# Moving one late low-part split of the second hidden layer from the Pool engine to the Vector engine in the closing slots

A Trainium2 kernel in raw Bass, reviewed for correctness before it was run.

## The reference

~~~python
import numpy as np
import jax
import jax.numpy as jnp
def _softmax(x, axis=-1):
    return jax.nn.softmax(x, axis=axis)
def _gelu(x):
    return jax.nn.gelu(x, approximate=True)
def _silu(x):
    return jax.nn.silu(x)
def _sigmoid(x):
    return jax.nn.sigmoid(x)
def _layernorm(x, axis=-1, eps=1e-05):
    m = jnp.mean(x, axis=axis, keepdims=True)
    v = jnp.var(x, axis=axis, keepdims=True)
    return (x - m) / jnp.sqrt(v + eps)
def _scatter_add(tgt, idx, src, axis=0):
    return tgt.at[idx].add(src)
def _segment_sum(src, seg, n):
    return jax.ops.segment_sum(src, seg, n)
kernel_name = 'mk_metaformer_d1_conv_nchw256_r2_0886f8'
def setup_inputs(seed: int=0):
    np.random.seed(seed)
    _w = jnp.asarray
    def _rec_inputs():
        import jax
        import jax.numpy as jnp
        _gk = jax.random.key(seed)
        x = -0.0003929 + 0.9999 * jax.random.normal(jax.random.fold_in(_gk, 1), (16, 128, 32, 32), jnp.float32)
        return x
    x = _rec_inputs()
    def _L0_conv_setup():
        import jax, jax.numpy as jnp
        import numpy as np
        NUM_HEADS = 8
        HEAD_DIM = 32
        LATENT = NUM_HEADS * HEAD_DIM
        IN_CH = 128
        key = jax.random.key(seed)
        k1, k2, k3, k4 = jax.random.split(key, 4)
        b, c, h, w = (16, IN_CH, 32, 32)
        net = jax.random.normal(k1, (b, c, h, w), dtype=jnp.float32)
        w_qkv = jax.random.normal(k2, (3 * LATENT, c), dtype=jnp.float32) / np.sqrt(c)
        w_out = jax.random.normal(k3, (c, LATENT), dtype=jnp.float32) / np.sqrt(LATENT)
        b_out = jax.random.normal(k4, (c,), dtype=jnp.float32) * 0.01
        return {'net': net, 'w_qkv': w_qkv, 'w_out': w_out, 'b_out': b_out}
    _L0_conv_all = _L0_conv_setup()
    _L0_conv_in = {k: v for k, v in _L0_conv_all.items() if k in ('w_qkv', 'w_out', 'b_out')}
    del _L0_conv_all
    def _L0_ffn_setup():
        import jax, jax.numpy as jnp
        import numpy as np
        BN_EPS = 0.001
        def _bn(h, g, b, m, v):
            return g * (h - m) * jax.lax.rsqrt(v + BN_EPS) + b
        key = jax.random.key(seed)
        ks = jax.random.split(key, 8)
        B, F, Df = (128, 32, 128)
        E, H, D = (8, 128, 128)
        s1 = 1.0 / np.sqrt(Df)
        s2 = 1.0 / np.sqrt(H)
        return {'x': jax.random.normal(ks[0], (B, F, Df), jnp.float32), 'Wr': jax.random.normal(ks[1], (Df, E), jnp.float32) * s1, 'br': jnp.zeros((E,), jnp.float32), 'W1': jax.random.normal(ks[2], (E, Df, H), jnp.float32) * s1, 'b1': jnp.zeros((E, H), jnp.float32), 'g1': jnp.ones((E, H), jnp.float32), 'be1': jnp.zeros((E, H), jnp.float32), 'm1': jnp.zeros((E, H), jnp.float32), 'v1': jnp.ones((E, H), jnp.float32), 'W2': jax.random.normal(ks[3], (E, H, H), jnp.float32) * s2, 'b2': jnp.zeros((E, H), jnp.float32), 'g2': jnp.ones((E, H), jnp.float32), 'be2': jnp.zeros((E, H), jnp.float32), 'm2': jnp.zeros((E, H), jnp.float32), 'v2': jnp.ones((E, H), jnp.float32), 'Wo': jax.random.normal(ks[4], (E, H, D), jnp.float32) * s2, 'bo': jnp.zeros((E, D), jnp.float32)}
    _L0_ffn_all = _L0_ffn_setup()
    _L0_ffn_in = {k: v for k, v in _L0_ffn_all.items() if k in ('Wr', 'br', 'W1', 'b1', 'g1', 'be1', 'm1', 'v1', 'W2', 'b2', 'g2', 'be2', 'm2', 'v2', 'Wo', 'bo')}
    del _L0_ffn_all
    return {'x': x, 'L0_conv_w_qkv': _L0_conv_in['w_qkv'], 'L0_conv_w_out': _L0_conv_in['w_out'], 'L0_conv_b_out': _L0_conv_in['b_out'], 'L0_ffn_Wr': _L0_ffn_in['Wr'], 'L0_ffn_br': _L0_ffn_in['br'], 'L0_ffn_W1': _L0_ffn_in['W1'], 'L0_ffn_b1': _L0_ffn_in['b1'], 'L0_ffn_g1': _L0_ffn_in['g1'], 'L0_ffn_be1': _L0_ffn_in['be1'], 'L0_ffn_m1': _L0_ffn_in['m1'], 'L0_ffn_v1': _L0_ffn_in['v1'], 'L0_ffn_W2': _L0_ffn_in['W2'], 'L0_ffn_b2': _L0_ffn_in['b2'], 'L0_ffn_g2': _L0_ffn_in['g2'], 'L0_ffn_be2': _L0_ffn_in['be2'], 'L0_ffn_m2': _L0_ffn_in['m2'], 'L0_ffn_v2': _L0_ffn_in['v2'], 'L0_ffn_Wo': _L0_ffn_in['Wo'], 'L0_ffn_bo': _L0_ffn_in['bo']}
def reference(x, L0_conv_w_qkv, L0_conv_w_out, L0_conv_b_out, L0_ffn_Wr, L0_ffn_br, L0_ffn_W1, L0_ffn_b1, L0_ffn_g1, L0_ffn_be1, L0_ffn_m1, L0_ffn_v1, L0_ffn_W2, L0_ffn_b2, L0_ffn_g2, L0_ffn_be2, L0_ffn_m2, L0_ffn_v2, L0_ffn_Wo, L0_ffn_bo):
    import jax
    import jax.numpy as jnp
    def _L0_conv_ref(net, w_qkv, w_out, b_out):
        import jax, jax.numpy as jnp
        import numpy as np
        NUM_HEADS = 8
        HEAD_DIM = 32
        LATENT = NUM_HEADS * HEAD_DIM
        IN_CH = 128
        b, c, h, w = net.shape
        n = h * w
        qkv = jnp.einsum('bchw,oc->bohw', net, w_qkv).reshape(b, 3, NUM_HEADS, HEAD_DIM, n)
        q, k, v = (qkv[:, 0], qkv[:, 1], qkv[:, 2])
        k = jax.nn.softmax(k, axis=-1)
        context = jnp.einsum('bhdn,bhen->bhde', k, v)
        out = jnp.einsum('bhde,bhdn->bhen', context, q)
        out = out.reshape(b, LATENT, h, w)
        out = jnp.einsum('blhw,cl->bchw', out, w_out) + b_out[None, :, None, None]
        return out
    def _L0_ffn_ref(x, Wr, br, W1, b1, g1, be1, m1, v1, W2, b2, g2, be2, m2, v2, Wo, bo):
        import jax, jax.numpy as jnp
        import numpy as np
        BN_EPS = 0.001
        def _bn(h, g, b, m, v):
            return g * (h - m) * jax.lax.rsqrt(v + BN_EPS) + b
        feat = jnp.mean(x, axis=0)
        w = jax.nn.softmax(feat @ Wr + br, axis=-1)
        h = jnp.einsum('bfd,edh->bfeh', x, W1) + b1
        h = jax.nn.relu(_bn(h, g1, be1, m1, v1))
        h = jnp.einsum('bfeh,ehk->bfek', h, W2) + b2
        h = jax.nn.relu(_bn(h, g2, be2, m2, v2))
        y = jnp.einsum('bfeh,ehd->bfed', h, Wo) + bo
        return jnp.einsum('bfed,fe->bfd', y, w)
    def _gn(v, G=32, eps=1e-05):
        B_, C_, H_, W_ = v.shape
        g = v.reshape(B_, G, C_ // G, H_, W_)
        m = jnp.mean(g, axis=(2, 3, 4), keepdims=True)
        s = jnp.var(g, axis=(2, 3, 4), keepdims=True)
        return ((g - m) / jnp.sqrt(s + eps)).reshape(v.shape)
    def _ln_c(v, eps=1e-06):
        m = jnp.mean(v, axis=1, keepdims=True)
        s = jnp.var(v, axis=1, keepdims=True)
        return (v - m) / jnp.sqrt(s + eps)
    def _ln_t(v, eps=1e-05):
        m = jnp.mean(v, axis=-1, keepdims=True)
        s = jnp.var(v, axis=-1, keepdims=True)
        return (v - m) / jnp.sqrt(s + eps)
    def _to_tokens(v):
        B_, C_, H_, W_ = v.shape
        return v.reshape(B_, C_, H_ * W_).transpose(0, 2, 1)
    def _from_tokens(t, like):
        B_, C_, H_, W_ = like.shape
        return t.transpose(0, 2, 1).reshape(B_, C_, H_, W_)
    x = x + _L0_conv_ref(_ln_c(x), L0_conv_w_qkv, L0_conv_w_out, L0_conv_b_out)
    t = _to_tokens(x)
    t = t + _L0_ffn_ref(_ln_t(t), L0_ffn_Wr, L0_ffn_br, L0_ffn_W1, L0_ffn_b1, L0_ffn_g1, L0_ffn_be1, L0_ffn_m1, L0_ffn_v1, L0_ffn_W2, L0_ffn_b2, L0_ffn_g2, L0_ffn_be2, L0_ffn_m2, L0_ffn_v2, L0_ffn_Wo, L0_ffn_bo)
    x = _from_tokens(t, x)
    return x
_drawn_inputs = setup_inputs
def setup_inputs(seed=0):
    import zlib
    import numpy as np
    out = dict(_drawn_inputs(seed))
    spreads = {'L0_ffn_br': (0.0, 0.305),
     'L0_ffn_b1': (0.0, 0.482),
     'L0_ffn_g1': (1.0, 0.2),
     'L0_ffn_be1': (0.0, 0.5),
     'L0_ffn_m1': (0.0, 0.474),
     'L0_ffn_v1': (1.0, 0.6),
     'L0_ffn_b2': (0.0, 0.349),
     'L0_ffn_g2': (1.0, 0.2),
     'L0_ffn_be2': (0.0, 0.369),
     'L0_ffn_m2': (0.0, 0.357),
     'L0_ffn_v2': (1.0, 0.6),
     'L0_ffn_bo': (0.0, 0.1)}
    factors = {'L0_conv_b_out': 6.122}
    for name, (base, spread) in spreads.items():
        noise = np.random.default_rng([zlib.crc32(name.encode()), seed]).standard_normal(out[name].shape)
        drawn = base * np.exp(spread * noise) if base else spread * noise
        out[name] = jnp.asarray(drawn.astype(out[name].dtype))
    for name, factor in factors.items():
        out[name] = (out[name] * factor).astype(out[name].dtype)
    return out
~~~

## The kernel before

This version passed the check below.

Parts that the change does not touch are left out, as marked.

~~~python
from contextlib import ExitStack
import numpy as np
import concourse.bass as bass
from concourse import mybir
F32 = mybir.dt.float32
F32R = mybir.dt.float32r
ALU = mybir.AluOpType
ACT = mybir.ActivationFunctionType
AX = mybir.AxisListType
IMAGES, C, SIDE = 16, 128, 32
PIXELS = SIDE * SIDE
CHUNKS = PIXELS // 128
HEADS, HEAD_DIM = 8, 32
LATENT = HEADS * HEAD_DIM
EXPERTS, HIDDEN = 8, 128
BANK = 512
LN_C_EPS, LN_T_EPS, BN_EPS = 1e-6, 1e-5, 1e-3
G1, V1, B1, M1, BE1, G2, V2, B2, M2, BE2 = range(10)
S1, T1, S2 = range(3)
MINUS_HALF, BN_EPS_K, ONE_C, MINUS_ONE = range(4)
CONSTANTS = {MINUS_HALF: -0.5, BN_EPS_K: BN_EPS, ONE_C: 1.0 / C, MINUS_ONE: -1.0}
TWO_MEAN, DIFFERENCE, SQUARES, BETWEEN, MINUS_MEAN, WITHIN, VARIANCE = range(7)
SHIFT, RSTD = range(2)
OF_X, OF_X1 = slice(0, 1), slice(1, 2)
def wait(engine, semaphore, count):
    if not isinstance(count, int) or count > 0:
        engine.wait_ge(semaphore, count)
def at(t, n):
    return isinstance(t, int) and t == n
def metaformer_kernel(nc, x, w_qkv, w_out, b_out, Wr, br, W1, W2, Wo, small, bo, ident_in, heads_in, out):
    SLOTS = IMAGES * EXPERTS
    L3_LAG = 4
    RING = 4
    BRIDGED = 6
    EARLY = 3
    ROUTER_AT = 24
    LAST_PIECES = [slice(0, BANK), slice(BANK, BANK + 256), slice(BANK + 256, PIXELS)]
    CONSTANTS_SET = 9 + len(CONSTANTS)
    x1_dram = nc.dram_tensor("x1_scratch", [IMAGES, C, PIXELS], F32, kind="Internal").ap()
    rows_dram = nc.dram_tensor("rows_scratch", [IMAGES + 4, 1, 3 * PIXELS], F32, kind="Internal").ap()
    route_dram = nc.dram_tensor("route_scratch", [EXPERTS, PIXELS], F32, kind="Internal").ap()
    with ExitStack() as ctx:
        def sb(name, shape, dt=F32):
            return ctx.enter_context(nc.sbuf_tensor(name, shape, dt))
        def sem(name):
            return ctx.enter_context(nc.semaphore(name))
        psum = ctx.enter_context(nc.psum_tensor("psum", [128, 8, BANK], F32))
# ... lines 48 to 151 left out
        SHARED = IMAGES - 4
        def scalar_share(image):
            return 4 if isinstance(image, int) and image >= SHARED else 2
        def in_count(u, r):
            return 4 * u - 4 * r + 16
# ... lines 157 to 177 left out
        feat_most = sb("feat_most", [C, PIXELS])
        h2w = [w_raw[:, p].rearrange("p e h -> p (e h)") for p in range(3)] + [feat_most[:]]
        h2_hi = [sb(f"h2_hi{p}", [HIDDEN, PIXELS], F32R) for p in range(2)] + xn_hi
        h2_lo = [sb(f"h2_lo{p}", [HIDDEN, PIXELS], F32R) for p in range(2)] + xn_lo
        x_in = [route_all[:, 6], route_all[:, 7], z2_early[0], z2_early[1]]
        x_tokens = [xT[:], as_tokens(4), xs_in[1][:].rearrange("p (n c) -> p n c", c=C), as_tokens(5)]
        x1_tokens = [x1T[:], w_raw[:, 2]]
        last_tokens, spare_norm = as_tokens(5), as_tokens(4)
        def rstd_rows(t):
            return xs_in[0][:] if isinstance(t, int) and t < 4 else w_raw[:, 0].rearrange("p e h -> p (e h)")
        by_head = feat_most[:].rearrange("p (j n) -> p j n", j=2)
        woutT = xs_in[0][:, 0:LATENT]
# ... lines 190 to 205 left out
        part_done = sem("part_done")
        h2w_done, h2_hi_done, h2_lo_done = sem("h2w_done"), sem("h2_hi_done"), sem("h2_lo_done")
        last_done, last_low_done = sem("last_done"), sem("last_low_done")
        xs_hi_done, xs_lo_done, x1_biased, out_done = sem("xs_hi_done"), sem("xs_lo_done"), sem("x1_biased"), sem("out_done")
        def slots(engine, slot, begin=BRIDGED):
            period = 2 * EXPERTS
            first = L3_LAG + EXPERTS
            for s in range(begin, first):
                slot(s, s, s // EXPERTS)
            trips = (SLOTS - first) // period - 1
            with engine.Fori(0, trips) as i:
                for k in range(first, first + period):
                    slot(period * i + k, k % period, 2 * i + k // EXPERTS)
            for s in range(first + trips * period, SLOTS + L3_LAG):
                slot(s, s % period, s // EXPERTS)
        def exists(s):
            return not isinstance(s, int) or 0 <= s < SLOTS
        block = ctx.enter_context(nc.Block())
        @block.sync
        def _(sp):
# ... lines 226 to 246 left out
            def step(t, r, s, n, a, c, f, d):
# ... lines 248 to 250 left out
                if a:
                    sp.wait_ge(rows_stored[p], stored_count(t, p))
                    wait(sp, x_scaled, t)
                    if at(t, 0):
                        sp.wait_ge(by_head_done, 1)
                    if not isinstance(t, int):
                        sp.wait_ge(w_split, 2)
                    sp.dma_start(rstd_rows(t), rows_dram[t, 0:1, PIXELS:2 * PIXELS].to_broadcast([128, PIXELS])).then_inc(r_loaded, 16)
                if not isinstance(t, int) or t >= 2:
                    sp.wait_ge(x1_stored[p], 8 * t - 8 * p)
                if not isinstance(t, int) or t + 4 < IMAGES:
                    sp.wait_ge(xn_lo_done, t + 1)
                    wait(sp, y_moved, t)
# ... lines 264 to 270 left out
                if at(t, IMAGES - 1):
# ... lines 272 to 274 left out
                    sp.dma_start(xs_in[1][:], x1_dram[1]).then_inc(xs_loaded[1], 16)
                if not isinstance(t, int) or t >= 2:
                    sp.wait_ge(x1t_done, t - 1)
                sp.dma_start(x_res[p][:], x[t]).then_inc(res_loaded[p], 16)
# ... lines 279 to 327 left out
        def _(pe):
            def step(t, r, s, n, a, c, f, d):
# ... lines 330 to 344 left out
                if f:
                    pe.wait_ge(x1_done, t - 1)
                    turn(p_chan, lambda n: x_res[p][:, 128 * n:128 * (n + 1)]).then_inc(x1t_done, 1)
                if s and not at(t, 0):
                    turn_x(t + 3, (r + 3) % 4, 2 * t + 1)
                if at(t, IMAGES - 1):
# ... lines 351 to 410 left out
            def turn_rows(t, k, bank):
                pe.wait_ge(ln_done, t + 3)
                wait(pe, rows_moved, t + 1)
                if bank is p_e and not at(t, -1):
                    pe.wait_ge(e_moved, 4 * t + 4)
                pe.transpose(bank[0:3 * CHUNKS, 384:512],
# ... lines 417 to 446 left out
            def k_half(t, p, j):
                half = slice(128 * j, 128 * (j + 1))
                if j == 0:
# ... lines 450 to 453 left out
                    else:
                        pe.wait_ge(xn_lo_done, t + 1)
                        pe.wait_ge(copy1_done, min(t + 3, IMAGES) if isinstance(t, int) else t + 3)
                if at(t, 0) and j == 1:
                    pe.wait_ge(by_head_moved, 1)
                for n in range(2):
                    px = slice(BANK * n, BANK * (n + 1))
                    if at(t, 0) and (j, n) == (0, 1):
                        pe.wait_ge(xn_lo_done, 1)
                    for w, xs in ((wkT_hi, xn_hi), (wkT_lo, xn_hi), (wkT_hi, xn_lo)):
                        mm = pe.matmul(k_out[j][:, px], w[:, half], xs[p][:, px],
                                       start=w is wkT_hi and xs is xn_hi, stop=xs is xn_lo)
                    mm.then_inc(k_done, 1)
            def turn_e(t, i):
# ... lines 468 to 478 left out
            def add_g(t, r, i):
                pe.wait_ge(e_moved, 4 * t + i + 1)
                if at(t, 0) and i == 0:
                    pe.wait_ge(bo_full_done, 1)
                for n in range(2):
# ... lines 484 to 488 left out
            def layer(dst, which, e, hi, lo, first, last):
                for w, part in ((w_hi, hi), (w_lo, hi), (w_hi, lo)):
                    for n in range(2):
                        px = slice(BANK * n, BANK * (n + 1))
                        mm = pe.matmul(dst[:, px], w[:, which, e, :], part[:, px],
                                       start=first and w is w_hi and part is hi, stop=last and part is lo, skip_group_check=True)
                return mm
            def router_product(first, source, column, start, stop):
# ... lines 497 to 504 left out
            def half_layer1(dst, s, n):
                px = slice(BANK * n, BANK * (n + 1))
                for w, part in ((w_hi, xs_hi[0]), (w_lo, xs_hi[0]), (w_hi, xs_lo[0])):
                    mm = pe.matmul(dst[:, px], w[:, 0, s, :], part[:, px], start=w is w_hi and part is xs_hi[0],
                                   stop=part is xs_lo[0], skip_group_check=True)
                return mm
            def half_layer2(n):
                px = slice(BANK * n, BANK * (n + 1))
                for w, part in ((w_hi, h1_hi[0]), (w_lo, h1_hi[0]), (w_hi, h1_lo[0])):
                    mm = pe.matmul(z2[:, px], w[:, 1, 0, :], part[:, px], start=w is w_hi and part is h1_hi[0],
                                   stop=part is h1_lo[0], skip_group_check=True)
                return mm
# ... lines 517 to 524 left out
            def layer2(s, k):
                pe.wait_ge(h1_lo_done, s + 1)
                if isinstance(s, int) and s <= EARLY:
                    wait(pe, z2_moved, s)
                elif at(s, EARLY + 1):
                    pe.wait_ge(h2w_done, EARLY)
                elif not at(s, SLOTS - 1):
                    pe.wait_ge(h2w_done, s)
                layer(z1[(k + 1) % 2] if at(s, SLOTS - 1) else z2, 1, k % EXPERTS, h1_hi[k % 2], h1_lo[k % 2],
                      True, True).then_inc(l2_done, 1)
            def layer3(s, k, image):
                e, r = (k - L3_LAG) % EXPERTS, (k - L3_LAG) % RING
                if not at(s, SLOTS - 1 + L3_LAG):
                    pe.wait_ge(h2_lo_done, s - L3_LAG + 1)
                if isinstance(s, int) and s == L3_LAG:
                    pe.wait_ge(bias_moved, 1)
                elif e == 0:
                    pe.wait_ge(out_done, image)
                if isinstance(s, int) and s == SLOTS - 1 + L3_LAG:
                    for n in range(2):
                        px = slice(BANK * n, BANK * (n + 1))
                        pe.wait_ge(last_low_done, n + 1)
                        for w, part in ((w_hi, h2_hi), (w_lo, h2_hi), (w_hi, h2_lo)):
                            mm = pe.matmul(y[:, px], w[:, 2, e, :], part[r][:, px], start=False, stop=part is h2_lo,
                                           skip_group_check=True)
                        mm.then_inc(l3_done, 1)
                else:
                    layer(y, 2, e, h2_hi[r], h2_lo[r], e == 0, e == EXPERTS - 1).then_inc(l3_done, 1)
            pe.wait_ge(const_set, 1)
            keep_running(6)
# ... lines 555 to 645 left out
            def slot(s, k, image):
                if exists(s):
                    layer1(s, k, image)
                if exists(s - 1):
                    layer2(s - 1, k - 1)
                if exists(s - L3_LAG):
                    layer3(s, k, image)
            slots(pe, slot, BRIDGED + 1)
        @block.scalar
        def _(act):
# ... lines 656 to 658 left out
            def step(t, r, s, n, a, c, f, d):
# ... lines 660 to 683 left out
                move_e(t, r, 1)
                if s and not at(t, 0):
                    copy_x(t + 3, (r + 3) % 4)
                if at(t, IMAGES - 1):
# ... lines 688 to 691 left out
                if at(t, IMAGES - 2):
                    first_xs_high(0)
                if a and not at(t, 0):
                    high_part(t, (r + 1) % 4, q)
                if not late:
                    move_e(t, r, 2)
                if at(t, IMAGES - 1):
# ... lines 699 to 713 left out
                if at(t, 2):
                    act.wait_ge(scaled, 2)
                    expert_weights_high(1)
                if d and not at(t, IMAGES - 1):
                    norm2_high(t - 3, r, x1_tokens[q], xn2T)
            def copy_x(u, k, src=p_k):
# ... lines 720 to 737 left out
            def move_rows(index, q, bank):
                act.wait_ge(rows_turned, index + 1)
                if not isinstance(index, int) or index >= 2:
                    act.wait_ge(rows_stored[q], stored_count(index, q) - 16)
                nc.scalar.activation(rows_out[q][:], bank[0:3 * CHUNKS, 384:512], ACT.Identity,
# ... lines 743 to 775 left out
            def h2_high(s, k):
                r = k % RING
                if at(s, SLOTS - 1):
                    for n in range(2):
                        px = slice(BANK * n, BANK * (n + 1))
                        act.wait_ge(h2w_done, SLOTS + n)
                        act.wait_ge(l3_done, SLOTS - RING)
                        nc.scalar.copy(h2_hi[r][:, px], h2w[r][:, px]).then_inc(h2_hi_done, 1)
                    return
                act.wait_ge(h2w_done, s + 2 if at(s, EARLY - 1) else s + 1)
                wait(act, l3_done, s - RING + 1)
                nc.scalar.copy(h2_hi[r][:], h2w[r]).then_inc(h2_hi_done, 1)
            act.dma_start(ident[:], ident_in).then_inc(ident_loaded, 16)
            act.dma_start(small_sb[:], small).then_inc(small_loaded, 16)
# ... lines 790 to 842 left out
            def slot(s, k, image):
                if exists(s) and not at(s, BRIDGED):
                    h1_high(s, k)
                if exists(s - 2):
                    h2_high(s - 2, k - 2)
                if k % EXPERTS == 4 and exists(s + EXPERTS):
                    p = 1 - k // EXPERTS
                    act.wait_ge(xs_made, image + 2)
# ... lines 851 to 854 left out
        def _(dve):
            flat = [w_raw[:, k].rearrange("p e h -> p (e h)") for k in range(3)]
            def step(t, r, s, n, a, c, f, d):
# ... lines 858 to 881 left out
                if at(t, 1):
                    scale_weights(1)
                if n and not at(t, 1):
                    statistics(t, slice(0 if n else 1, 2 if d else 1))
                if at(t, 0):
# ... lines 887 to 889 left out
                if c:
                    dve.wait_ge(m_hi_done, t)
                    nc.vector.tensor_tensor(mT_lo[:], p_g[:, 256:384], mT_hi[:].bitcast(F32), ALU.subtract).then_inc(m_lo_done, 1)
                if at(t, 1):
                    statistics(t, OF_X)
# ... lines 895 to 903 left out
                if a:
                    dve.wait_ge(xn_hi_done, t + 2)
                    nc.vector.tensor_tensor(xn_lo[q][:], x_in[(r + 1) % 4], xn_hi[q][:].bitcast(F32), ALU.subtract).then_inc(xn_lo_done, 1)
                if s:
                    halves(0, x_tokens[(r + 3) % 4], t + 3)
# ... lines 909 to 925 left out
            def centre(k, n, order):
# ... lines 927 to 930 left out
                return nc.vector.tensor_tensor(wqkv_sb[:, k:k + n, :], wqkv_sb[:, k:k + n, :],
                                               w_mean[:, k:k + n].unsqueeze(2).to_broadcast([128, n, C]), ALU.subtract)
            def scale_weights(k):
                dve.wait_ge(expert_w, 6 * 16)
# ... lines 935 to 943 left out
            def statistics(t, ks):
# ... lines 945 to 950 left out
                nc.vector.tensor_tensor(o[:, TWO_MEAN], h[:, :, :, 1], h[:, :, :, 4], ALU.add)
                nc.vector.tensor_tensor(o[:, DIFFERENCE], h[:, :, :, 1], h[:, :, :, 4], ALU.subtract)
                nc.vector.tensor_tensor(o[:, SQUARES], h[:, :, :, 2], h[:, :, :, 5], ALU.add).then_inc(sums_done, 1)
                dve.wait_ge(sums_done, t + 3)
# ... lines 955 to 969 left out
            def h1_low(s, k, src=None):
                r = k % 2
                dve.wait_ge(h1_hi_done, s + 1)
                nc.vector.scalar_tensor_tensor(out=h1_lo[r][:], in0=z1[r] if src is None else src, scalar=0.0, in1=h1_hi[r][:].bitcast(F32),
                                               op0=ALU.max, op1=ALU.subtract).then_inc(h1_lo_done, 1)
            def weigh(s, k):
                e = k % EXPERTS
                z, weights = z2, route_all[:, e, :]
                if isinstance(s, int) and s < EARLY:
                    dve.wait_ge(z2_moved, s + 1)
                    z = z2_early[s]
                else:
                    dve.wait_ge(l2_done, s + 1)
                    if at(s, SLOTS - 1):
                        z = z1[(k + 1) % 2]
                if at(s, 0) or at(s, 1):
                    dve.wait_ge(spread, s + 1)
                    weights = (p_late, p_k)[s]
                elif isinstance(s, int) and s < EXPERTS + 2:
                    dve.wait_ge(route_loaded[e], 16)
                wait(dve, h2_hi_done, s - RING + 1)
                wait(dve, h2_lo_done, s - RING + 1)
                pieces = (slice(0, BANK), slice(BANK, PIXELS)) if at(s, SLOTS - 1) else (slice(0, PIXELS),)
                for px in pieces:
                    nc.vector.scalar_tensor_tensor(out=h2w[k % RING][:, px], in0=z[:, px], scalar=minus_t2[:, e:e + 1], in1=weights[:, px],
                                                   op0=ALU.max, op1=ALU.mult).then_inc(h2w_done, 1)
            def finish(b, p):
# ... lines 997 to 1011 left out
            dve.wait_ge(wk_hi_done, 1)
            nc.vector.tensor_tensor(wkT_lo[:], p_chan[:, 0:LATENT], wkT_hi[:].bitcast(F32), ALU.subtract).then_inc(wk_moved, 1)
            scale_first(0)
            scale_first(1)
            dve.wait_ge(xn0_hi_done, 1)
            nc.vector.tensor_tensor(xn_lo[0][:, 0:BANK], x_in[0][:, 0:BANK], xn_hi[0][:, 0:BANK].bitcast(F32),
                                    ALU.subtract).then_inc(xn0_lo_done, 1)
            dve.wait_ge(xn_hi_done, 1)
            nc.vector.tensor_tensor(xn_lo[0][:, BANK:PIXELS], x_in[0][:, BANK:PIXELS], xn_hi[0][:, BANK:PIXELS].bitcast(F32),
                                    ALU.subtract).then_inc(xn_lo_done, 1)
            halves(0, x_tokens[1], 1)
            statistics(-1, OF_X)
            rounds(dve, step)
            halves_part(1, x1T, IMAGES - 2, 0, CHUNKS).then_inc(stats_done[1], 1)
            dve.wait_ge(exp_done, 2 * IMAGES)
            nc.vector.reciprocal(rsum[:], sums[1][:]).then_inc(rsum_done, 1)
            dve.wait_ge(rsum_done, IMAGES)
            dve.wait_ge(y_done, IMAGES)
            dve.wait_ge(m_done, IMAGES - 1)
            for j in range(2):
                ins = nc.vector.tensor_scalar(y_sb[:, j, :], p_g[:, 128 * j:128 * (j + 1)], rsum[:, j:j + 1], None, ALU.mult)
            ins.then_inc(y_moved, 1)
            statistics(IMAGES + 1, OF_X1)
            dve.wait_ge(m_hi_done, IMAGES)
            nc.vector.tensor_tensor(mT_lo[:], p_g[:, 256:384], mT_hi[:].bitcast(F32), ALU.subtract).then_inc(m_lo_done, 1)
            dve.wait_ge(mx_done, IMAGES)
            dve.wait_ge(res_loaded[1], 8 * IMAGES)
            nc.vector.scalar_tensor_tensor(out=x_res[1][:], in0=p_chan, scalar=bout_sb[:, 0:1], in1=x_res[1][:],
                                           op0=ALU.add, op1=ALU.add).then_inc(x1_done, 1)
            h1_low(1, 1, p_k)
            halves(1, last_tokens, IMAGES - 1)
            statistics(IMAGES + 2, OF_X1)
            h1_low(2, 2)
            def by_pixel(columns):
                return columns.rearrange("p (c j x) -> p j c x", c=2, j=4)
            def by_chunk(tile):
                return tile.rearrange("p (j c) e -> p j c e", j=4)
            def factor(k):
                return norms[:, k, RSTD, 1, :].rearrange("p (j c) -> p j c", j=4).unsqueeze(3).to_broadcast([128, 4, 2, EXPERTS])
            dve.wait_ge(shares_turned, 1)
            dve.wait_ge(ln_done, IMAGES + 4)
            nc.vector.tensor_tensor(by_chunk(terms_sum[:, 0]), by_pixel(p_chan[:, BANK:BANK + 256])[:, :, :, 0:EXPERTS], factor(1), ALU.mult)
            dve.wait_ge(shares_turned, 2)
            nc.vector.tensor_tensor(by_chunk(terms_sum[:, 1]), by_pixel(p_chan[:, 0:256])[:, :, :, 0:EXPERTS],
                                    by_chunk(br_sb[:].unsqueeze(1).to_broadcast([128, CHUNKS, EXPERTS])), ALU.add).then_inc(part_done, 1)
            dve.wait_ge(part_done, 2)
            nc.vector.tensor_tensor(terms_sum[:, 0], terms_sum[:, 0], terms_sum[:, 1], ALU.add)
            dve.wait_ge(ln_done, IMAGES + 5)
            nc.vector.tensor_tensor(by_chunk(terms_sum[:, 2]), by_pixel(p_chan[:, BANK:BANK + 256])[:, :, :, EXPERTS:2 * EXPERTS],
                                    factor(2), ALU.mult).then_inc(part_done, 1)
            dve.wait_ge(part_done, 3)
            nc.vector.tensor_tensor(logits[:], terms_sum[:, 0], terms_sum[:, 2], ALU.add).then_inc(step_done, 1)
            dve.wait_ge(step_done, 1)
            nc.vector.tensor_reduce(top[:], logits[:], AX.X, ALU.max).then_inc(step_done, 1)
            dve.wait_ge(step_done, 2)
            nc.vector.tensor_tensor(shifted[:], logits[:], top[:].unsqueeze(2).to_broadcast([128, CHUNKS, EXPERTS]),
                                    ALU.subtract).then_inc(step_done, 1)
            dve.wait_ge(grown_done, 1)
            nc.vector.tensor_reduce(total[:], grown[:], AX.X, ALU.add).then_inc(step_done, 1)
            dve.wait_ge(step_done, 4)
            nc.vector.reciprocal(share[:], total[:]).then_inc(step_done, 1)
            dve.wait_ge(step_done, 5)
            nc.vector.tensor_tensor(route[:].rearrange("p e n -> p n e"), grown[:], share[:].unsqueeze(2).to_broadcast([128, CHUNKS, EXPERTS]),
                                    ALU.mult).then_inc(route_done, 1)
            h1_low(3, 3)
            h1_low(4, 4)
            weigh(0, 0)
            weigh(1, 1)
            weigh(3, 3)
            weigh(2, 2)
            h1_low(5, 5)
            weigh(4, 4)
            def slot(s, k, image):
                if k % EXPERTS == L3_LAG and exists(s - EXPERTS):
                    finish(image - 1, 1 - k // EXPERTS)
                if exists(s):
                    h1_low(s, k)
                if exists(s - 1):
                    weigh(s - 1, k - 1)
            slots(dve, slot)
            r = (SLOTS - 1) % RING
            for n in range(2):
                px = slice(BANK * n, BANK * (n + 1))
                dve.wait_ge(h2_hi_done, SLOTS + n)
                nc.vector.tensor_tensor(h2_lo[r][:, px], h2w[r][:, px], h2_hi[r][:, px].bitcast(F32),
                                        ALU.subtract).then_inc(last_low_done, 1)
            dve.wait_ge(x1_biased, IMAGES)
            for n, px in enumerate(LAST_PIECES):
                dve.wait_ge(l3_done, SLOTS + (n > 0))
                nc.vector.tensor_tensor(x_res[1][:, px], y[:, px], x_res[1][:, px], ALU.add).then_inc(last_done, 1)
        @block.gpsimd
        def _(pool):
            nc.gpsimd.memset(minus_mean[:], -1.0 / 128).then_inc(const_set, 1)
            nc.gpsimd.memset(feat[:], 0.0).then_inc(const_set, 1)
            nc.gpsimd.memset(row_bias[:], 0.0).then_inc(const_set, 1)
            nc.gpsimd.memset(t2_diag[:], 0.0).then_inc(const_set, 1)
            nc.gpsimd.memset(wr_wide[:], 0.0).then_inc(const_set, 1)
            for k, value in CONSTANTS.items():
                nc.gpsimd.memset(const[:, k], value).then_inc(const_set, 1)
            nc.gpsimd.memset(norms[:], 0.0).then_inc(const_set, 1)
            nc.gpsimd.memset(eps[:, 0], LN_C_EPS).then_inc(const_set, 1)
            nc.gpsimd.memset(eps[:, 1], LN_T_EPS).then_inc(const_set, 1)
            pool.wait_ge(const_set, CONSTANTS_SET - 1)
            nc.gpsimd.memset(row_bias[0:CHUNKS], 1.0).then_inc(const_set, 1)
            steps = [0]
            def bn(ins):
                steps[0] += 1
                ins.then_inc(bn_step, 1)
                pool.wait_ge(bn_step, steps[0])
            pool.wait_ge(small_loaded, 16)
            def scales(k, g, v, s):
                bn(nc.gpsimd.tensor_tensor(bn_std[:, k], small_sb[:, v], const[:, BN_EPS_K, 0:EXPERTS], ALU.add))
                bn(nc.gpsimd.tensor_tensor(bn_tmp[:, k], bn_std[:, k], const[:, MINUS_HALF, 0:EXPERTS], ALU.pow))
                bn(nc.gpsimd.tensor_tensor(cols[:, s], bn_tmp[:, k], small_sb[:, g], ALU.mult))
            def first_layer():
                scales(0, G1, V1, S1)
                nc.gpsimd.tensor_copy(ln_wait[:], cols[:, S1]).then_inc(scale1_done, 1)
            def first_shifts():
                bn(nc.gpsimd.tensor_tensor(bn_std[:, 0], small_sb[:, B1], small_sb[:, M1], ALU.subtract))
                bn(nc.gpsimd.tensor_tensor(bn_tmp[:, 0], bn_std[:, 0], cols[:, S1], ALU.mult))
                bn(nc.gpsimd.tensor_tensor(bn_std[:, 0], bn_tmp[:, 0], small_sb[:, BE1], ALU.add))
                nc.gpsimd.tensor_tensor(cols[:, T1], bn_std[:, 0], const[:, ONE_C, 0:EXPERTS], ALU.mult).then_inc(first_cols_done, 1)
            def second_layer():
                scales(1, G2, V2, S2)
                bn(nc.gpsimd.tensor_tensor(bn_std[:, 1], small_sb[:, B2], small_sb[:, M2], ALU.subtract))
                bn(nc.gpsimd.tensor_tensor(bn_tmp[:, 1], bn_std[:, 1], cols[:, S2], ALU.mult))
                nc.gpsimd.tensor_tensor(t2[:], bn_tmp[:, 1], small_sb[:, BE2], ALU.add).then_inc(cols_done, 1)
                pool.wait_ge(cols_done, 1)
                nc.gpsimd.tensor_tensor(minus_t2[:], t2[:], const[:, MINUS_ONE, 0:EXPERTS], ALU.mult)
                nc.gpsimd.tensor_copy(t2_diag[:, :, 0], t2[:]).then_inc(t2_ready, 1)
            first_layer()
            def statistics(t, k, ks):
                pool.wait_ge(var_done, t + 3)
                wait(pool, rows_turned, t - 2)
                wait(pool, e_moved, min(4 * t - 4, 4 * IMAGES) if isinstance(t, int) else 4 * t - 4)
                ins = nc.gpsimd.tensor_tensor(norms[:, k, RSTD, ks], terms[:, VARIANCE, ks],
                                              const[:, MINUS_HALF].rearrange("p (k n) -> p k n", k=2)[:, ks], ALU.pow)
                if ks.stop == 1:
                    ins.then_inc(ln_done, 1)
                else:
                    ins.then_inc(rstd_done, 1)
                    pool.wait_ge(rstd_done, t - 2)
                    nc.gpsimd.tensor_tensor(norms[:, k, SHIFT, 1], terms[:, MINUS_MEAN, 1], norms[:, k, RSTD, 1],
                                            ALU.mult).then_inc(ln_done, 1)
            def norm2(image, k, src, out, chunks):
                pool.wait_ge(ln_done, image + 6)
                wait(pool, feat_done, min(image, IMAGES - 2) if isinstance(image, int) else image)
                nc.gpsimd.tensor_tensor(ln_wait[:], const[:, ONE_C, 0:CHUNKS], const[:, ONE_C, 0:CHUNKS], ALU.add)
                for n in chunks:
                    ins = nc.gpsimd.tensor_scalar(out[:, n, :], src[:, n, :], norms[:, k, RSTD, 1, n:n + 1],
                                                  norms[:, k, SHIFT, 1, n:n + 1], ALU.mult, ALU.add)
                ins.then_inc(norm2_last, 1)
            def scale_x(t, k):
                pool.wait_ge(r_loaded, 16 * t + 16)
                pool.wait_ge(tx_done, t + 2)
                nc.gpsimd.tensor_tensor(x_in[k], x_in[k], rstd_rows(t), ALU.mult).then_inc(x_scaled, 1)
            def scale_xs(b, p):
                pool.wait_ge(xs_loaded[p], 8 * b + (8 if p else 16))
                pool.wait_ge(rows_loaded, 16 * b + 16)
                nc.gpsimd.tensor_tensor(xs_in[p][:], xs_in[p][:], rows[:, PIXELS:], ALU.mult).then_inc(xs_scaled, 1)
            def shift_xs(b, p):
                pool.wait_ge(xs_scaled, b + 1)
                nc.gpsimd.tensor_tensor(xs_in[p][:], xs_in[p][:], rows[:, 0:PIXELS], ALU.add).then_inc(xs_made, 1)
            def low_part(k, count):
                pool.wait_ge(w_hi_done, count)
                nc.gpsimd.tensor_tensor(w_lo[:, k].rearrange("p e h -> p (e h)"), w_raw[:, k].rearrange("p e h -> p (e h)"),
                                        w_hi[:, k].rearrange("p e h -> p (e h)").bitcast(F32), ALU.subtract).then_inc(w_split, 1)
            def split_low(b, p):
                pool.wait_ge(xs_hi_done, b + 1)
                nc.gpsimd.tensor_tensor(xs_lo[p][:], xs_in[p][:], xs_hi[p][:].bitcast(F32), ALU.subtract).then_inc(xs_lo_done, 1)
            def h2_low(s, k):
                r = k % RING
                pool.wait_ge(h2_hi_done, s + 1)
                nc.gpsimd.tensor_tensor(h2_lo[r][:], h2w[r], h2_hi[r][:].bitcast(F32), ALU.subtract).then_inc(h2_lo_done, 1)
            def step(t, r, s, n, a, c, f, d):
                q = 1 - r % 2
                if at(t, 1):
                    low_part(2, 1)
                if at(t, 2):
                    low_part(0, 2)
                if at(t, 3):
                    low_part(1, 3)
                if a:
                    pool.wait_ge(var_done, t + 3)
                    scale_x(t, (r + 1) % 4)
                if n or d:
                    statistics(t, r, slice(0 if n else 1, 2 if d else 1))
                if at(t, IMAGES - 2):
                    pool.wait_ge(xn_lo_done, IMAGES)
                    split_low(0, 0)
                if d:
                    norm2(t - 3, r, x1_tokens[q], xn2T, range(scalar_share(t - 3), CHUNKS))
                    if at(t, IMAGES - 1):
                        statistics(IMAGES, 0, OF_X1)
                    add_feature(t - 3, xn2T)
            def add_feature(image, normed):
                pool.wait_ge(norm2_first, image + 1)
                pool.wait_ge(norm2_last, image + 1)
                wait(pool, feat_done, image)
                nc.gpsimd.tensor_tensor(feat[:], feat[:], normed[:], ALU.add).then_inc(feat_done, 1)
            statistics(-2, 2, OF_X)
            first_shifts()
            second_layer()
            statistics(-1, 3, OF_X)
            rounds(pool, step)
            def bias_x1(b, p):
                pool.wait_ge(x1_loaded[p], 8 * b + (8 if p else 16))
                nc.gpsimd.tensor_tensor(x_res[p][:], x_res[p][:], bias_out, ALU.add).then_inc(x1_biased, 1)
            norm2(IMAGES - 3, 0, x1_tokens[1], spare_norm, range(4, CHUNKS))
            statistics(IMAGES + 1, 1, OF_X1)
            add_feature(IMAGES - 3, spare_norm)
            scale_xs(1, 1)
            statistics(IMAGES + 2, 2, OF_X1)
            pool.wait_ge(route_done, 1)
            shift_xs(1, 1)
            split_low(1, 1)
            h2_low(0, 0)
            h2_low(1, 1)
            h2_low(2, 2)
            pool.wait_ge(bias_moved, 1)
            h2_low(3, 3)
            def slot(s, k, image):
                if exists(s - 2) and not at(s, SLOTS + 1):
                    h2_low(s - 2, k - 2)
                if k % EXPERTS == 1 and exists(s + EXPERTS):
                    scale_xs(image + 1, 1 - k // EXPERTS)
                if k % EXPERTS == 3 and exists(s + EXPERTS):
                    shift_xs(image + 1, 1 - k // EXPERTS)
                if k % EXPERTS == 5 and exists(s + EXPERTS):
                    split_low(image + 1, 1 - k // EXPERTS)
                if k % EXPERTS == 7 and exists(s + EXPERTS):
                    bias_x1(image, k // EXPERTS)
                if at(s, SLOTS - 5):
                    bias_x1(IMAGES - 1, 1)
            slots(pool, slot)
def kernel(x, L0_conv_w_qkv, L0_conv_w_out, L0_conv_b_out, L0_ffn_Wr, L0_ffn_br, L0_ffn_W1, L0_ffn_b1, L0_ffn_g1,
           L0_ffn_be1, L0_ffn_m1, L0_ffn_v1, L0_ffn_W2, L0_ffn_b2, L0_ffn_g2, L0_ffn_be2, L0_ffn_m2, L0_ffn_v2,
           L0_ffn_Wo, L0_ffn_bo):
    import concourse.bacc as bacc
    from concourse.bass_utils import run_bass_kernel_spmd as run
    small = np.stack([np.asarray(a) for a in (
        L0_ffn_g1, L0_ffn_v1, L0_ffn_b1, L0_ffn_m1, L0_ffn_be1,
        L0_ffn_g2, L0_ffn_v2, L0_ffn_b2, L0_ffn_m2, L0_ffn_be2)]).transpose(2, 0, 1)
    arrays = {
        "x": np.asarray(x).reshape(IMAGES, C, PIXELS),
        "w_qkv": np.asarray(L0_conv_w_qkv),
        "w_out": np.asarray(L0_conv_w_out),
        "b_out": np.asarray(L0_conv_b_out).reshape(C, 1),
        "Wr": np.asarray(L0_ffn_Wr),
        "br": np.ascontiguousarray(np.broadcast_to(np.asarray(L0_ffn_br)[None, :], (128, EXPERTS))),
        "W1": np.asarray(L0_ffn_W1),
        "W2": np.asarray(L0_ffn_W2),
        "Wo": np.asarray(L0_ffn_Wo),
        "small": np.ascontiguousarray(small),
        "bo": np.asarray(L0_ffn_bo),
        "ident": np.eye(128, dtype=np.float32),
        "heads": np.kron(np.eye(128 // HEAD_DIM), np.ones((HEAD_DIM, HEAD_DIM))).astype(np.float32),
    }
    nc = bacc.Bacc("TRN2", target_bir_lowering=False, num_devices=1)
    arrays = {f"in_{name}": np.ascontiguousarray(a) for name, a in arrays.items()}
    args = [nc.dram_tensor(name, a.shape, F32, kind="ExternalInput").ap() for name, a in arrays.items()]
    out = nc.dram_tensor("out_0", [IMAGES, C, PIXELS], F32, kind="ExternalOutput").ap()
    metaformer_kernel(nc, *args, out)
    result = run(nc, [arrays], core_ids=[0]).results[0]["out_0"]
    return result.reshape(IMAGES, C, SIDE, SIDE)
~~~

## The change

In the last slots the Pool engine's fp32 subtraction for slot SLOTS-2 lies on the path to the final third-layer products. The change gives that one split, `h2w - h2_hi` into `h2_lo`, to the Vector engine, which has finished weighing by then and is faster at two-input elementwise work. Pool skips the slot, and the Vector engine raises the same `h2_lo_done` count so that TensorE's waits keep their numbers. The split of slot SLOTS-1, already on the Vector engine, follows as before.

~~~diff
--- before.py
+++ after.py
@@ -1088,8 +1088,11 @@
                     h1_low(s, k)
                 if exists(s - 1):
                     weigh(s - 1, k - 1)
             slots(dve, slot)
+            r = (SLOTS - 2) % RING
+            dve.wait_ge(h2_hi_done, SLOTS - 1)
+            nc.vector.tensor_tensor(h2_lo[r][:], h2w[r], h2_hi[r][:].bitcast(F32), ALU.subtract).then_inc(h2_lo_done, 1)
             r = (SLOTS - 1) % RING
             for n in range(2):
                 px = slice(BANK * n, BANK * (n + 1))
                 dve.wait_ge(h2_hi_done, SLOTS + n)
@@ -1230,9 +1233,9 @@
             h2_low(2, 2)
             pool.wait_ge(bias_moved, 1)
             h2_low(3, 3)
             def slot(s, k, image):
-                if exists(s - 2) and not at(s, SLOTS + 1):
+                if exists(s - 2) and not at(s, SLOTS) and not at(s, SLOTS + 1):
                     h2_low(s - 2, k - 2)
                 if k % EXPERTS == 1 and exists(s + EXPERTS):
                     scale_xs(image + 1, 1 - k // EXPERTS)
                 if k % EXPERTS == 3 and exists(s + EXPERTS):
~~~

## The check

The check is the build for the chip, then a run in the instruction-level simulator with its race detector on. The run must end, and the outputs must be finite and agree with the reference within bounds. The ways it can end:

A. it passes
B. a data race: two accesses to the same memory (SBUF, PSUM or DRAM) that nothing orders, a PSUM bank conflict among them
C. a semaphore race: a wait that different increments can meet, or an increment or clear that is not ordered with a wait and can change what the wait sees
D. deadlock or hang: instructions wait on each other for ever, whether the build finds the cycle, the simulator stops, or the run times out
E. NaN or inf turns up in an output or on the way
F. wrong values: finite, but they differ from the reference by more than the check allows
G. a read of memory that was never written or still holds another tile's data, or an access out of bounds
H. the build refuses the kernel: no space, an operand or instruction that the hardware rules do not allow, or a check of the builder such as low-precision accumulation
I. the chip stops the program with an error

## The review, before the run

SLOTS is 128. `slots` unrolls 6..11, loops 6 trips of 16 (12..107) and unrolls 108..131. So `at(s, SLOTS)` meets a plain integer, and Pool skips exactly `h2_low(126)`; 127 was already skipped. At k % 8 == 0 Pool has no other work in that slot.

**Operands of the new instruction.** r = 126 % 4 = 2.
- `h2w[2]` is written by the Vector engine's own `weigh(126)`. `h2_hi[2]` is written by ScalarE's `h2_high(126)`, which waits for `h2w_done` 127. `dve.wait_ge(h2_hi_done, SLOTS - 1)` covers both. `weigh(127)` writes ring place 3, so it does not overlap.
- `h2_lo[2]` last held slot 122. `h2_high(126)` waits for `l3_done` 123, so TensorE has finished reading it, and Pool's old write came before that read. Safe.
- Shapes, dtypes and the bitcast match the Pool form that passed. Both inputs are full 128-partition SBUF operands. Numerics are the same subtraction.

**Deadlock.** The Vector engine waits for `h2_hi_done` 127. That needs `weigh(126)`, earlier in its own queue, and third-layer products through slot 122. No cycle. The total of `h2_lo_done` is still 127, so every wait can be met.

**Semaphore `h2_lo_done`: the place that deserves the least trust.** It used to rise only on Pool, in slot order, so count n meant slots 0..n-1 were split. Now Pool gives 126 increments (slots 0..125) and the Vector engine gives one, for slot 126. TensorE's closing waits, `pe.wait_ge(h2_lo_done, s - L3_LAG + 1)`, ask for 125, 126 and 127 for slots 124, 125 and 126.

What does the Vector engine know of Pool when it increments?
- `weigh(127)` waits for `h2_lo_done` 124, so Pool's slots 0..123 are finished.
- `h2_hi_done` 127 comes from ScalarE, which waits only for `h2w_done` 127 and `l3_done` 123. Neither implies Pool's slots 124 or 125.
- `l2_done` 128 comes from `layer2(127)`. In TensorE's order this precedes the `layer3` that waits for 125; the last third-layer product before it waited for 124.
- `bias_x1` at slot SLOTS-5 is earlier Pool work, and its wait (`x1_biased`) stands after the new instruction. It orders nothing here.

So Pool's increments for 124 and 125 are unordered with the Vector engine's. With 124 counted, the Vector engine's increment alone could satisfy TensorE's wait for 125. TensorE would then read `h2_lo[0]` while Pool may still be writing it. The wait for 126 has the same fault with `h2_lo[1]`. Only 127 names a unique set, since it needs all increments.

Timing probably hides this. Pool's slot 125 starts after `h2_high(125)`, roughly two slots before `weigh(127)` ends, and takes about 2.2 µs for 1024 columns by the Trainium skill's GPSIMD measurements. The values would then be right in the simulated run. A detector that examines orderings rather than the arrival that happened should still object, because different increments can meet the same wait. The neighbouring split of slot 127 uses its own `last_low_done`, which avoids exactly this mixing.

**Other effects.** `last_low_done` counts are unchanged. Waits on `h2_lo_done` in `weigh` stop at 124, all before the Vector engine's increment, so only Pool can meet them. The pieces of `last_done` and the PSUM reads are untouched. There are no new PSUM accesses, allocations or unwritten reads.

A data-race report on `h2_lo[0]` or `h2_lo[1]` is the alternative face of the same fault, but the ambiguous semaphore is the more direct finding.

Chances: A 9%, B 6%, C 81%, D 1%, E 0.5%, F 1%, G 0.5%, H 0.5%, I 0.5%.

Forecast: C.

## The result

The version failed with a semaphore race.

~~~text
SemaphoreRace: DVE (I-5169) increments semaphore 224:h2_lo_done from 126 to 127 and is not ordered after PE (I-2871)'s wait for it >= 125, which can be met by Pool (I-5762) (incremented it to 125) and also by this update: on hardware the wait may pass after either.
~~~

## The repair

A later version passed the same check. Against the failing version:

~~~diff
--- before.py
+++ after.py
@@ -528,28 +528,30 @@
                     wait(pe, z2_moved, s)
                 elif at(s, EARLY + 1):
                     pe.wait_ge(h2w_done, EARLY)
                 elif not at(s, SLOTS - 1):
                     pe.wait_ge(h2w_done, s)
                 layer(z1[(k + 1) % 2] if at(s, SLOTS - 1) else z2, 1, k % EXPERTS, h1_hi[k % 2], h1_lo[k % 2],
                       True, True).then_inc(l2_done, 1)
             def layer3(s, k, image):
                 e, r = (k - L3_LAG) % EXPERTS, (k - L3_LAG) % RING
-                if not at(s, SLOTS - 1 + L3_LAG):
+                if at(s, SLOTS - 2 + L3_LAG):
+                    pe.wait_ge(last_low_done, 1)
+                elif not at(s, SLOTS - 1 + L3_LAG):
                     pe.wait_ge(h2_lo_done, s - L3_LAG + 1)
                 if isinstance(s, int) and s == L3_LAG:
                     pe.wait_ge(bias_moved, 1)
                 elif e == 0:
                     pe.wait_ge(out_done, image)
                 if isinstance(s, int) and s == SLOTS - 1 + L3_LAG:
                     for n in range(2):
                         px = slice(BANK * n, BANK * (n + 1))
-                        pe.wait_ge(last_low_done, n + 1)
+                        pe.wait_ge(last_low_done, n + 2)
                         for w, part in ((w_hi, h2_hi), (w_lo, h2_hi), (w_hi, h2_lo)):
                             mm = pe.matmul(y[:, px], w[:, 2, e, :], part[r][:, px], start=False, stop=part is h2_lo,
                                            skip_group_check=True)
                         mm.then_inc(l3_done, 1)
                 else:
                     layer(y, 2, e, h2_hi[r], h2_lo[r], e == 0, e == EXPERTS - 1).then_inc(l3_done, 1)
             pe.wait_ge(const_set, 1)
             keep_running(6)
             pe.wait_ge(ident_loaded, 16)
@@ -1085,19 +1087,20 @@
                 if k % EXPERTS == L3_LAG and exists(s - EXPERTS):
                     finish(image - 1, 1 - k // EXPERTS)
                 if exists(s):
                     h1_low(s, k)
                 if exists(s - 1):
                     weigh(s - 1, k - 1)
             slots(dve, slot)
             r = (SLOTS - 2) % RING
             dve.wait_ge(h2_hi_done, SLOTS - 1)
-            nc.vector.tensor_tensor(h2_lo[r][:], h2w[r], h2_hi[r][:].bitcast(F32), ALU.subtract).then_inc(h2_lo_done, 1)
+            dve.wait_ge(l3_done, SLOTS - 1 - RING)
+            nc.vector.tensor_tensor(h2_lo[r][:], h2w[r], h2_hi[r][:].bitcast(F32), ALU.subtract).then_inc(last_low_done, 1)
             r = (SLOTS - 1) % RING
             for n in range(2):
                 px = slice(BANK * n, BANK * (n + 1))
                 dve.wait_ge(h2_hi_done, SLOTS + n)
                 nc.vector.tensor_tensor(h2_lo[r][:, px], h2w[r][:, px], h2_hi[r][:, px].bitcast(F32),
                                         ALU.subtract).then_inc(last_low_done, 1)
             dve.wait_ge(x1_biased, IMAGES)
             for n, px in enumerate(LAST_PIECES):
                 dve.wait_ge(l3_done, SLOTS + (n > 0))
~~~

## Which parts matter

Each of these was run through the same check:

- only the part of the repair at lines 537 to 537 (from `if not at(s, SLOTS - 1 + L3_LAG):`) of the failing version: failed with a semaphore race, as before
- only the part of the repair at lines 546 to 546 (from `pe.wait_ge(last_low_done, n + 1)`) of the failing version: failed with a semaphore race, as before
- only the part of the repair at lines 1094 to 1094 (from `nc.vector.tensor_tensor(h2_lo[r][:], h2w[r], h2_hi[r][:].bitcast(F32),`) of the failing version: deadlocked ("DeadlockException: Deadlock detected! / simulate(): machine quiescent with 32 timeline(s) still parked — deadlock: /   core 0 I-2885: parked on DeviceAcquire { device: Engine { engine: PE, component: WAIT_STAGE }, role: OTHER, parts: DeviceParts { mask: 65535, mode: 0 } }")
- the repair without its part at lines 537 to 537 (from `if not at(s, SLOTS - 1 + L3_LAG):`) of the failing version: deadlocked ("DeadlockException: Deadlock detected! / simulate(): machine quiescent with 32 timeline(s) still parked — deadlock: /   core 0 I-2885: parked on DeviceAcquire { device: Engine { engine: PE, component: WAIT_STAGE }, role: OTHER, parts: DeviceParts { mask: 65535, mode: 0 } }")
- the repair without its part at lines 546 to 546 (from `pe.wait_ge(last_low_done, n + 1)`) of the failing version: failed with a data race ("RaceCondition: Single-core race (core 0) / READ(xn_hi1) without proper synchronization with prior op WRITE(xn_hi1) which is Activation instruction #584, but this READ is only synchronized with Activation instructions through #583. / Prior Instruction I-3889 : ACT TensorCopy wait:S[l3_done]>=124 out=[dt.float32r@xn_hi1_set:[[1024, 128], [1, 512]]] in=[dt.float32@feat_most_set:[[1024, 128], [1, 512]]]  update:S[h2_hi_done]++1")
- the repair without its part at lines 1094 to 1094 (from `nc.vector.tensor_tensor(h2_lo[r][:], h2w[r], h2_hi[r][:].bitcast(F32),`) of the failing version: failed with a semaphore race, as before

## Why

**The fault.** One semaphore, `h2_lo_done`, gained a second writer whose increment has no order with Pool's last two. Pool's guard `not at(s, SLOTS) and not at(s, SLOTS + 1)` leaves Pool 126 increments, for slots 0 to 125. The Vector engine adds one for slot 126 through `.then_inc(h2_lo_done, 1)`. TensorE still reads the count as slot order: `pe.wait_ge(h2_lo_done, s - L3_LAG + 1)` asks for 125, 126 and 127 for slots 124, 125 and 126.

The Vector engine's latest waits before its increment that bear on this are these. `weigh(127)` waited for `h2_lo_done` 124 and `l2_done` 128. `h2_hi_done` 127 comes from ScalarE, which waited for `h2w_done` 127 and `l3_done` 123. In TensorE's order `layer2(127)` stands in slot 128, after the third-layer product that waited for 124 and before the one that waits for 125. So the increment is ordered after the wait for 124, but not after the wait for 125.

The count can therefore reach 125 through Pool's slot 124, or through the Vector engine's slot 126 on top of 124. In the second case TensorE reads `h2_lo[0]` before Pool's split is known to be done. In the simulated run Pool came first and the Vector engine moved the count from 126 to 127. The detector objects to the order that is not excluded. By the same count the wait for 126 is ambiguous too; the message names only 125.

**What removes it.** The essential line is the new signal on the Vector engine's split, `.then_inc(last_low_done, 1)`. Every run without that part still ends in a semaphore race. It makes `h2_lo_done` a Pool-only count and leaves `last_low_done` a Vector-only count.

The other two parts renumber TensorE's waits to match.

- Without `pe.wait_ge(last_low_done, 1)` for slot 126, TensorE asks `h2_lo_done` for 127, while all increments in the program add up to 126. The runs with the signal's part alone, and with the repair lacking this part, both deadlock. Nobody holds anything here: no instruction is left to raise the count.
- Without `pe.wait_ge(last_low_done, n + 2)`, count 1 already stands for slot 126, so both waits of the last product can pass one split too early. That run reports a read of `xn_hi1`, which is `h2_hi[3]`, without order after ScalarE's copy that waits for `l3_done` 124, one half of `h2_high(127)`.

After the repair count 1 means slot 126, and 2 and 3 mean the halves of slot 127. Slot 126's product needs no further wait on Pool, since TensorE already waited for 126 on `h2_lo_done`. This is a cure: each count is raised by one engine in program order.

**Not settled.** The added `dve.wait_ge(l3_done, SLOTS - 1 - RING)` asks for 123, the count `h2_high(126)` already waits for before raising `h2_hi_done` to 127. By the code it adds no order and has nothing to do with this fault, but a repair without it was not run. A version that keeps `h2_lo_done` and makes the Vector engine wait for Pool's 126 first was not run either. The xn_hi1 message prints no offset, so it does not say which half of that copy it means.

## On a chip

It could do harm: if the Vector engine's increment came before Pool finished slot 124 or 125, TensorE could multiply by an `h2_lo` tile that is stale or partly written, giving wrong low parts in the last image, and nothing shown would report it. This rests on the code's missing order, on the tool's statement that on hardware the wait may pass after either, and on the Trainium skill's overview, which says engines run in parallel and meet only through semaphores. In the simulated run Pool came first, and nothing shown says how often a chip would take the other order.

## The review in hindsight

The review was right in letter and cause. The step that decided it was to list what the Vector engine knows of Pool at its increment: "Neither implies Pool's slots 124 or 125". It then matched that against TensorE's remaining waits, and the wait for 125 that it named first is the one in the tool's message.

It also placed `layer2(127)` between the waits for 124 and 125, which explains why the lower waits are clean. Separating timing from order was sound: "The values would then be right in the simulated run" agrees with the message, where the count went from 126 to 127 by the Vector engine. It pointed to `last_low_done` as the semaphore that avoids the mixing, and the repair uses it. No real flaw shows.

## What to carry to other kernels

When one item of a counted series moves to another engine, its increment should not stay on the old semaphore unless it is ordered after every wait on that semaphore for a lower count, or after all the increments that such a wait counts; a total that still adds up does not show which increments make a count below it. Give the moved item a semaphore raised by the new engine alone, and renumber every wait on both semaphores in the same change. The partial runs show the cost of forgetting one: here a wait left on the old count deadlocked, and waits left one too low on the new count were reported as a data race.
